# A change to a kernel

A Trainium2 kernel in raw Bass. Each change is traced through the code before it is run; then its result is given, and at the end why.

## The inputs

From the reference program:

~~~python
kernel_name = 'mk_decoder_postln_d1_seqx_r4_547b1c'
~~~

The reference program's inputs, by name, type and shape:

~~~text
x: float32 [2, 1024, 256]
ctx_1024: float32 [2, 77, 256]
mask_1x1xSxS2_ff0: float32 [1, 1, 1024, 77]
L0_attn_norm1_w: float32 [256]
L0_attn_norm2_w: float32 [256]
L0_attn_g_wq: float32 [256, 256]
L0_attn_g_kv_down: float32 [256, 64]
L0_attn_g_k_up: float32 [64, 64]
L0_attn_g_v_up: float32 [64, 64]
L0_attn_g_wo: float32 [256, 256]
L0_attn_l_wq: float32 [256, 256]
L0_attn_l_wk: float32 [256, 64]
L0_attn_l_wv: float32 [256, 64]
L0_attn_l_wo: float32 [256, 256]
L0_xattn_Wq: float32 [256, 256]
L0_xattn_bq: float32 [256]
L0_xattn_Wk: float32 [256, 256]
L0_xattn_bk: float32 [256]
L0_xattn_Wv: float32 [256, 256]
L0_xattn_bv: float32 [256]
L0_xattn_Wo: float32 [256, 256]
L0_xattn_bo: float32 [256]
L0_ffn_router_w: float32 [8, 256]
L0_ffn_gate_w: float32 [8, 1024, 256]
L0_ffn_up_w: float32 [8, 1024, 256]
L0_ffn_down_w: float32 [8, 256, 1024]
~~~

## The kernel

This version passes the check below. Parts that the changes do not touch are left out, as marked.

~~~python
from contextlib import ExitStack
import numpy as np
import concourse.bass as bass
from concourse import mybir
P = 128
NB, S, D = 2, 1024, 256
T = NB * S
NT = T // P
TB = S // P
DC = D // P
H, G, HD = 16, 4, 16
HG = H // G
LAT = 64
WIN = 64
U = 4
NI = NT // U
XB = U // 2
QKV = (H + 2 * G) * HD
QKH = H + G
VW = 3 * HD + 1
BG = NB * G
EPS_RMS, EPS_LN = 1e-6, 1e-5
SCALE = float(HD) ** -0.5
HIDE = -30000.0
F32, F32R = mybir.dt.float32, mybir.dt.float32r
BF16, F16 = mybir.dt.bfloat16, mybir.dt.float16
ALU = mybir.AluOpType
ACT = mybir.ActivationFunctionType
AX = mybir.AxisListType
ds = bass.ds
GLOBAL_UNITS = [(q, k) for q in range(TB) for k in range(q + 1)]
GLOBAL_STEPS = [[(q, k, P) for q, k in GLOBAL_UNITS[n:n + 2]] for n in range(0, len(GLOBAL_UNITS), 2)]
LOCAL_STEPS = [[(q, q, P)] + [(q, q - 1, WIN)] * (q > 0) for q in range(TB)]
STEPS = [GLOBAL_STEPS, LOCAL_STEPS]
DONE = [[max(n for n, step in enumerate(steps) if step[-1][0] >= q and step[0][0] <= q) for q in range(TB)]
        for steps in STEPS]
BASE = [0, BG * len(GLOBAL_STEPS)]
BANKS = 3
SLOTS = 4
RUNS = [[SLOTS, SLOTS, SLOTS, 3, 3], [SLOTS, SLOTS]]
SLOT_OF = [[m for run in runs for m in range(run)] for runs in RUNS]
BANK_OF = [[n % BANKS for n in range(len(steps))] for steps in STEPS]
since = lambda of: [next(d for d in range(1, 17) if of[(n - d) % len(of)] == of[n]) for n in range(len(of))]
BANK_REUSE, SLOT_REUSE = [since(of) for of in BANK_OF], [since(of) for of in SLOT_OF]
CL = 77
CH = H // 2
CS = 2 * U
CLS = 4
LATE = 3
FMAX = float(np.finfo(np.float32).max)
E, FI = 8, 1024
FC = FI // P
FP = FC // 2
BLK = 256
BA = BLK // P
NBLK = (2 * T + E * (BLK - 1)) // BLK
NJ = T // BLK
THIRD = DC * FI
START = CS + 1
def build_decoder(nc, x, wq0, kvdT, kvup, wo0, wq1, wk1, wv1, wo1, n1, n2, rope, tri,
                  ctxT, mask, xwq, xwk, xwv, xwo, xbq, xbk, xbv, xbo, router, experts, small, out):
    ctx = ExitStack()
    with ctx:
        def sb(name, shape, dt=F32):
            return ctx.enter_context(nc.sbuf_tensor(name, shape, dt))
        def sem(name):
            return ctx.enter_context(nc.semaphore(name))
        X = sb("X", [P, NT, D])
# ... lines 69 to 74 left out
        ST = sb("ST", [P, NT, 6])
        MV = sb("MV", [P, NT, 2])
        EB = sb("EB", [P, NBLK], mybir.dt.int32)
        SLOT = sb("SLOT", [P, 2, NT], mybir.dt.uint32)
        CO = sb("CO", [P, 2, NT])
        ONES = sb("ONES", [P, P])
        middle = ExitStack()
        def mb(name, shape, dt=F32):
            return middle.enter_context(nc.sbuf_tensor(name, shape, dt))
        ssq = mb("ssq", [P, NT])
        XN = mb("XN", [P, U, D])
        XT = mb("XT", [P, U, DC, P])
        WX = mb("WX", [P, 4, DC, D])
        ctx_sb = mb("ctx_sb", [P, DC, NB * CL])
        xb = mb("xb", [P, 2, DC])
        BV = mb("BV", [CL, D])
        BO = mb("BO", [P, D])
        KZ = mb("KZ", [P, NB, DC, CH, CL])
        VX = mb("VX", [CL, NB, H, HD + 1])
        MF = mb("MF", [P, NT, CL])
        RW = mb("RW", [P, DC, E])
        LG = mb("LG", [P, NT, E])
        early = ExitStack()
        def eb(name, shape, dt=F32):
            return early.enter_context(nc.sbuf_tensor(name, shape, dt))
        OA = eb("OA", [P, NT, D])
        W = [eb(f"W{l}", [P, DC, QKV]) for l in range(2)]
        WO = [eb(f"WO{l}", [P, DC, D]) for l in range(2)]
# ... lines 103 to 109 left out
        KB = eb("KB", [P, DC, NB * CL])
        RS = eb("RS", [P, 4, U, QKH * HD])
        RAW, SQ = RS[:, 0], RS[:, 1]
# ... lines 113 to 116 left out
        RQ = eb("RQ", [P, U * H, HD])
        RK = eb("RK", [P, U * G, HD])
        QS = eb("QS", [P, U * H, 4, HD], F16)
        KS = eb("KS", [P, U * G, 8, HD], F16)
        QT = eb("QT", [P, H // 2, T], F16)
        KT = eb("KT", [P, 2 * G, T], F16)
        VA = eb("VA", [P, U * G, HD])
        VL = eb("VL", [P, U * G, HD])
        VS = eb("VS", [P, NT * G, VW], BF16)
        PF = RS[:].rearrange("p a u n -> p (a u n)")[:, 0:SLOTS * 1024].rearrange("p (s n) -> p s n", s=SLOTS)
        PL = QS[:].rearrange("p n c d -> p (n c d)")[:, 0:SLOTS * 1024].rearrange("p (s n) -> p s n", s=SLOTS)
        OS = eb("OS", [P, 2, HG, HD])
        OR = eb("OR", [P, 2, HG, 1])
        early.close()
        cross = ExitStack()
        def cb(name, shape, dt=F32):
            return cross.enter_context(nc.sbuf_tensor(name, shape, dt))
        XS = cb("XS", [P, 2, U, D])
        XM = cb("XM", [P, 2, DC, U * P])
        QC = cb("QC", [P, DC, T])
        QG = cb("QG", [P, DC, U * P])
        CLG = cb("CLG", [P, CLS, CH, CL])
        CMX = cb("CMX", [P, 2, CH, 1])
        CPX = cb("CPX", [P, 2, CH, CL])
        CPT = cb("CPT", [CL, CH, P])
        CR = cb("CR", [P, 2, CH, 1])
        OX = cb("OX", [P, NT, D])
        rt = {n: cb(f"rt_{n}", [P, NT, E]) for n in
# ... lines 145 to 147 left out
        SW = cb("SW", [P, NT, 2 * E])
        TOT = cb("TOT", [P, NT, 2 * E])
        GTJ = cb("GTJ", [P, E, NJ])
        LEB = cb("LEB", [P, NBLK, E])
        EBF = cb("EBF", [P, NBLK])
        POSF = cb("POSF", [P, 2, NT])
        cross.close()
        middle.close()
        RAWW = sb("RAWW", [P, 3, THIRD])
        WH = [sb(f"WH{a}", [P, 3, THIRD], F32R) for a in range(2)]
        WL = [sb(f"WL{a}", [P, 3, THIRD], F32R) for a in range(2)]
        XR = sb("XR", [P, 2, BA, D])
        XH = [sb(f"XH{a}", [P, DC, BLK], F32R) for a in range(2)]
        XL = [sb(f"XL{a}", [P, DC, BLK], F32R) for a in range(2)]
        SG = sb("SG", [P, 2, 2, BLK])
        HF = sb("HF", [P, 2, 2, BLK])
        HH = [sb(f"HH{a}", [P, FC, BLK], F32R) for a in range(2)]
        HL = [sb(f"HL{a}", [P, FC, BLK], F32R) for a in range(2)]
        EO = sb("EO", [P, 2, BA, D])
        YB = RAWW[:].rearrange("p w n -> p (w n)")[:, 0:2 * 2 * U * D].rearrange("p (s k u d) -> p s k u d", s=2, k=2, u=U)
        XG = nc.dram_tensor("XG", [NBLK * BLK, D], F32).ap()
        YG = nc.dram_tensor("YG", [NBLK * BLK, D], F32).ap()
        PS = ctx.enter_context(nc.psum_tensor("PS", [P, 8, 512], F32))
# ... lines 171 to 215 left out
        s_ckz = sem("s_ckz")
# ... lines 217 to 221 left out
        s_cqe = sem("s_cqe")
        s_qg = sem("s_qg")
        s_ostage = sem("s_ostage")
        s_cs = sem("s_cs")
# ... lines 226 to 228 left out
        s_cexp = sem("s_cexp")
        s_cpt = sem("s_cpt")
        s_cpe = sem("s_cpe")
        s_cpv = sem("s_cpv")
        s_crec = sem("s_crec")
        s_con = sem("s_con")
        s_cwo = sem("s_cwo")
# ... lines 236 to 239 left out
        s_route = sem("s_route")
# ... lines 241 to 267 left out
        NLOAD = 12 * 16
        NCLOAD = 13 * 16
        NSHARES = 19
        NROUTE = 51
        KZf = KZ[:].rearrange("p b c h k -> p (b c h k)")
        VXf = VX[:].rearrange("k b h d -> k (b h d)")
        own = small_sb[:, 0:CH]
        expert_no = small_sb[:, 8:16]
        block_rows = small_sb[:, 16:16 + E * NJ]
        block_no = small_sb[:, 16 + E * NJ:16 + E * NJ + NBLK]
        before = small_sb[:, 16 + E * NJ + NBLK:]
        NDVE = 5
        NVS = 4
# ... lines 281 to 321 left out
            def load_weights(m):
                e = sp.value_load(EB[0:1, ds(m, 1)], min_val=0, max_val=E - 1)
                for w in range(3):
                    sp.wait_ge(s_wlo, START + m * 3 + w - 2)
                    sp.dma_start(RAWW[:, w, :], experts[ds(e, 1), :, w * THIRD:(w + 1) * THIRD]
                                 .rearrange("a p n -> p (a n)")).then_inc(s_wl[w], 16)
            def load_rows(m, par):
                sp.wait_ge(s_bt, START + m - 1)
                sp.dma_start(XR[:, par], XG[ds(m * BLK, BLK), :].rearrange("(a p) d -> p a d", p=P)).then_inc(s_xbl[par], 16)
# ... lines 331 to 343 left out
        def _(pool):
# ... lines 345 to 356 left out
            def rotate_and_stack(l, i):
# ... lines 358 to 371 left out
                last.then_inc(s_rot2, 1)
                pool.tensor_tensor(VL[:], VA[:], part[0], ALU.subtract).then_inc(s_vs, 1)
                pool.wait_ge(s_vs, START + n * NVS + 2)
                pool.tensor_copy(part[1], VL[:]).then_inc(s_vs, 1)
                pool.wait_ge(s_vs, START + n * NVS + 3)
                pool.tensor_tensor(part[2], VL[:], part[1], ALU.subtract).then_inc(s_vs, 1)
                pool.wait_ge(s_dve, START + n * NDVE + 5)
                pool.tensor_tensor(QS[:, :, 3, :], RQ[:], QS[:, :, 0, :], ALU.subtract).then_inc(s_stack, 1)
            def low_parts(l, it):
                for n, step in enumerate(STEPS[l]):
                    at = BASE[l] + it * len(STEPS[l]) + n
                    cut, cols = low_share(step)
                    pool.wait_ge(s_exp, START + at + 1)
                    pool.wait_ge(s_pv, START + at - SLOT_REUSE[l][n] + 1)
                    pf = PF[:, SLOT_OF[l][n], cut:cols]
                    pool.tensor_tensor(PL[:, SLOT_OF[l][n], cut:cols], pf, high_part(pf), ALU.subtract).then_inc(s_lowp, 1)
            for l in range(2):
                with pool.Fori(0, NI) as i:
                    rotate_and_stack(l, i)
                with pool.Fori(0, BG) as it:
                    low_parts(l, it)
            pool.sem_inc(s_xb, START)
            pool.sem_inc(s_qg, START)
            pool.sem_inc(s_ostage, START)
            with pool.Fori(0, NI // 2) as j:
                for a in range(2):
                    i = j * 2 + a
                    pool.wait_ge(s_xn, START + 4 * NI + i + 1)
                    pool.tensor_tensor(X[:, ds(i * U, U), :], XS[:, a], BO[:].unsqueeze(1).to_broadcast([P, U, D]),
                                       ALU.add).then_inc(s_xb, 1)
            pool.wait_ge(s_cqe, START + NI * DC)
            with pool.Fori(0, NI) as i:
                for u in range(U):
                    pool.wait_ge(s_cs, START + (i - 1) * CS + (u + 1) * DC)
                    pool.tensor_copy(QG[:, :, u * P:(u + 1) * P], QC[:, :, ds((i * U + u) * P, P)]).then_inc(s_qg, 1)
            with pool.Fori(0, NI // 2) as j:
                for a in range(2):
                    i = j * 2 + a
                    pool.wait_ge(s_con, START + (i + 1) * CS)
                    pool.wait_ge(s_xt, START + (5 * NI + i - 1) * XB)
                    pool.tensor_copy(XS[:, a], OX[:, ds(i * U, U), :]).then_inc(s_ostage, 1)
            pool.wait_ge(s_route, NROUTE)
            pool.wait_ge(s_clear, 16 * (NBLK))
            for k in range(2):
                for t in range(NT):
# ... lines 417 to 419 left out
            def store_block(m, par):
                pool.wait_ge(s_eo, START + m + 1)
                pool.dma_start(YG[ds(m * BLK, BLK), :].rearrange("(a p) d -> p a d", p=P), EO[:, par]).then_inc(s_yg, 16)
                pool.wait_ge(s_yg, 16 * m + 16)
                pool.sem_inc(s_eof, 1)
# ... lines 425 to 438 left out
        def _(act):
# ... lines 440 to 443 left out
            act.sem_inc(s_hroot, START)
            act.sem_inc(s_keep, START)
            act.sem_inc(s_dup, START)
            act.sem_inc(s_qe, START)
            act.sem_inc(s_exp, START)
            for s in (s_cqe, s_cexp, s_cpe, s_rle, s_wh, s_bh, s_silu, s_hh, s_eo):
                act.sem_inc(s, START)
            def squares(n, i):
                act.wait_ge(s_ssq, START + n)
                act.activation(RAW.rearrange("p u n -> p (u n)")[:, 0:U * D],
                               X[:, ds(i * U, U), :].rearrange("p u n -> p (u n)"), ACT.Square).then_inc(s_square, 1)
            def stage(l, i):
                act.wait_ge(s_xt, START + ((2 * l + 1) * NI + i) * XB)
                act.copy(XN[:], OA[:, ds(i * U, U), :]).then_inc(s_xn, 1)
            def squares_of_result(i):
                act.wait_ge(s_res, START + i + 1)
                squares(NI + i, i)
            def tiles_out(k, i):
                for v in range(XB):
                    act.wait_ge(s_xt, START + (k * NI + i) * XB + v + 1)
                    act.copy(XT[:, 2 * v:2 * v + 2].rearrange("p u c n -> p (u c n)"), PS[:, v, :]).then_inc(s_xte, 1)
            def project(l, i, tiles):
                n = l * NI + i
                for u in tiles:
                    act.wait_ge(s_proj, START + n * U + u + 1)
                    if u == 0:
                        act.wait_ge(s_rot2, START + n)
                        act.wait_ge(s_hss, START + n)
                        act.wait_ge(s_vs, START + n * NVS)
                    act.copy(RAW[:, u, :], ps_p[:, u, 0:QKH * HD])
                    act.copy(VA[:, u * G:(u + 1) * G, :], ps_p[:, u, QKH * HD:QKV])
                    act.activation(SQ[:, u, :], ps_p[:, u, 0:QKH * HD], ACT.Square).then_inc(s_raw, 1)
            def head_roots(l, i):
                act.wait_ge(s_hss, START + l * NI + i + 1)
                act.activation(sr[:], ss[:], ACT.Sqrt, bias=eps[:, 0:1], scale=1.0 / HD).then_inc(s_hroot, 1)
            def copies(l, i):
                n = l * NI + i
                act.wait_ge(s_dve, START + n * NDVE + 5)
                act.copy(QS[:, :, 1, :], QS[:, :, 0, :])
                act.wait_ge(s_split, START + n + 1)
                k2 = KS[:].rearrange("p n (r c) d -> p n r (c d)", r=4)
                act.copy(k2[:, :, 1:4, :], k2[:, :, 0:1, :].to_broadcast([P, U * G, 3, 2 * HD])).then_inc(s_dup, 1)
            def stacks_out(l, i, tiles):
                for u in tiles:
                    act.wait_ge(s_qkt, START + (l * NI + i) * U + u + 1)
                    act.copy(QT[:, :, ds((i * U + u) * P, P)], ps_q[u % 2]).then_inc(s_qe, 1)
# ... lines 490 to 503 left out
            def exponentials(l, it):
                for n, step in enumerate(STEPS[l]):
                    at = BASE[l] + it * len(STEPS[l]) + n
                    cols = sum(HG * w for _, _, w in step)
                    act.wait_ge(s_score, START + at + 1)
                    act.wait_ge(s_pv, START + at - SLOT_REUSE[l][n] + 1)
                    act.activation(PF[:, SLOT_OF[l][n], 0:cols], ps_s[:, BANK_OF[l][n], 0:cols], ACT.Exp, scale=SCALE).then_inc(s_exp, 1)
# ... lines 511 to 540 left out
            def roots(n):
                act.wait_ge(s_mv, n)
                act.activation(root[:], MV[:, :, 1], ACT.Sqrt, bias=eps[:, 1:2]).then_inc(s_root, 1)
            roots(1)
            with act.Fori(0, NI // 2) as j:
                for a in range(2):
# ... lines 547 to 552 left out
                    for o in range(DC):
                        act.wait_ge(s_cq, START + i * DC + o + 1)
                        act.activation(QC[:, o, ds(i * (U * P), U * P)], PS[:, 2 + o, :], ACT.Identity,
                                       bias=xb[:, 0, o:o + 1]).then_inc(s_cqe, 1)
            def transposed_out(at):
                act.wait_ge(s_cpt, START + at + 1)
                act.copy(CPT[:].rearrange("k h n -> k (h n)"), PS[0:CL, 0:2, :].rearrange("k a n -> k (a n)")).then_inc(s_cpe, 1)
            def cross_group(i, first=False):
                for m in range(CS):
                    at = i * CS + m
                    if not (first and m < LATE - 1):
                        transposed_out(at - LATE + 1)
                    act.wait_ge(s_csub, START + at + 1)
                    act.wait_ge(s_cpt, START + at - 1)
                    act.activation(CPX[:, m % 2], CLG[:, m % CLS], ACT.Exp).then_inc(s_cexp, 1)
            nc.scalar.preload_act_table(ACT.Exp)
            cross_group(0, first=True)
            with act.Fori(1, NI) as i:
                cross_group(i)
            for m in range(LATE - 1):
                transposed_out(NI * CS - LATE + 1 + m)
            with act.Fori(0, NI) as i:
                tiles_out(5, i)
            roots(2)
            with act.Fori(0, NI) as i:
                act.wait_ge(s_xn, START + 5 * NI + i + 1)
                act.copy(X[:, ds(i * U, U), :], XN[:]).then_inc(s_keep, 1)
                tiles_out(6, i)
                act.wait_ge(s_rl, START + i + 1)
                act.copy(LG[:, ds(i * U, U), :], PS[:, 2, 0:U * E].rearrange("p (u e) -> p u e", e=E)).then_inc(s_rle, 1)
            act.wait_ge(s_route, 12)
            act.activation(rc["e"][:], rc["d"][:], ACT.Exp).then_inc(s_gap, 1)
            def high_weights(m, par, w):
                act.wait_ge(s_wl[w], 16 * m + 16)
                if w == 0:
                    act.wait_ge(s_gu, START + (m - 1) * FP)
                if w == 2:
                    act.wait_ge(s_down, START + m - 1)
                act.copy(WH[par][:, w, :], RAWW[:, w, :]).then_inc(s_wh, 1)
            def high_rows(m, par):
                act.wait_ge(s_bt, START + m + 1)
                act.copy(XH[par][:].rearrange("p c n -> p (c n)"), PS[:, 7, :]).then_inc(s_bh, 1)
            def expert_block(m, par, first=False, last=False):
                for q in range(FP):
                    at = m * FP + q
# ... lines 598 to 610 left out
            def block_out(m, par):
                act.wait_ge(s_down, START + m + 1)
                act.wait_ge(s_eof, START + m - 1)
                act.copy(EO[:, par].rearrange("p a d -> p (a d)"), PS[:, 4 + par, :]).then_inc(s_eo, 1)
# ... lines 615 to 628 left out
        def _(dve):
# ... lines 630 to 643 left out
            def sums(n, i):
                dve.wait_ge(s_square, START + n + 1)
                dve.tensor_reduce(ssq[:, ds(i * U, U)], RAW.rearrange("p u n -> p (u n)")[:, 0:U * D]
                                  .rearrange("p (u n) -> p u n", u=U), AX.X, ALU.add).then_inc(s_ssq, 1)
            def statistics(i):
                for u in range(U):
                    last = dve.bn_stats(ST[:, ds(i * U + u, 1), :].rearrange("p a s -> p (a s)"),
                                        X[:, ds(i * U + u, 1), :].rearrange("p a d -> p (a d)"))
                last.then_inc(s_stat, 1)
            def add_product(l, i):
                dve.wait_ge(s_oproj, START + (l * NI + i) * U + U)
                xs = X[:, ds(i * U, U), :]
                dve.tensor_tensor(xs, xs, ps_p[:, :, 0:D], ALU.add).then_inc(s_res, 1)
            def normalise(l, i):
                dve.wait_ge(s_xt, START + (2 * l * NI + i) * XB)
                dve.tensor_tensor(XN[:], X[:, ds(i * U, U), :],
                                  rstd[:, ds(i * U, U)].unsqueeze(2).to_broadcast([P, U, D]), ALU.mult).then_inc(s_xn, 1)
# ... lines 661 to 687 left out
            def split(l, i):
                n = l * NI + i
                step = START + n * NDVE
                dve.wait_ge(s_qkt, START + n * U)
                dve.wait_ge(s_dve, step + 4)
                dve.tensor_copy(KS[:, :, 0, :], RK[:])
                dve.tensor_copy(QS[:, :, 0, :], RQ[:]).then_inc(s_dve, 1)
                dve.wait_ge(s_dve, step + 5)
                dve.tensor_tensor(KS[:, :, 1, :], RK[:], KS[:, :, 0, :], ALU.subtract).then_inc(s_split, 1)
                dve.tensor_tensor(QS[:, :, 2, :], RQ[:], QS[:, :, 0, :], ALU.subtract).then_inc(s_rest, 1)
            def stack_out(l, i, u):
                k4 = KT[:].rearrange("p (g e) t -> p g e t", e=2)
                t = ds((i * U + u) * P, P)
                dve.wait_ge(s_qkt, START + (l * NI + i) * U + u + 1)
                dve.tensor_copy(k4[0:64, :, 0, t], ps_k[u % 2][0:64])
                dve.tensor_copy(k4[64:P, :, 1, t], ps_k[u % 2][64:P]).then_inc(s_ke, 1)
            def attend(l, it, first=False):
                for n, step in enumerate(STEPS[l]):
# ... lines 706 to 714 left out
                    pf = PF[:, SLOT_OF[l][n], 0:cut]
                    dve.tensor_tensor(PL[:, SLOT_OF[l][n], 0:cut], pf, high_part(pf), ALU.subtract).then_inc(s_low, 1)
                    for pair, q in done:
                        divide(l, pair, q)
            def add_parts(l, it, q):
                dve.wait_ge(s_pv, START + BASE[l] + it * len(STEPS[l]) + DONE[l][q] + 1)
                dve.reciprocal(OR[:, q % 2], ps_o[:, q % 2, :, 3 * HD:VW])
                dve.tensor_reduce(OS[:, q % 2], ps_o[:, q % 2, :, 0:3 * HD].rearrange("p h (c d) -> p h d c", c=3),
                                  AX.X, ALU.add).then_inc(s_osum, 1)
            def divide(l, it, q):
                dve.wait_ge(s_osum, START + l * BG * TB + it * TB + q + 1)
                dve.tensor_tensor(OA[:, ds(it // G * TB + q, 1), ds(it % G * (HG * HD), HG * HD)]
                                  .rearrange("p a (h d) -> p (a h) d", h=HG),
                                  OS[:, q % 2], OR[:, q % 2].to_broadcast([P, HG, HD]), ALU.mult).then_inc(s_on, 1)
            def context():
                dve.wait_ge(s_cload, NCLOAD)
                dve.wait_ge(s_ckv, 1)
                for o in range(DC):
                    last = dve.tensor_scalar(KB[:, o, :], PS[:, 6, o * NB * CL:(o + 1) * NB * CL], xb[:, 1, o:o + 1], None, ALU.add)
                for b in range(NB):
                    last = dve.tensor_tensor(VX[:, b, :, 0:HD], PS[0:CL, 7, b * D:(b + 1) * D].rearrange("k (h d) -> k h d", h=H),
                                             BV[:].rearrange("k (h d) -> k h d", h=H), ALU.add)
                last.then_inc(s_ckb, 1)
                dve.wait_ge(s_ckb, 1)
                for b in range(NB):
                    for o in range(DC):
                        last = dve.tensor_tensor(KZ[:, b, o], KB[:, o, b * CL:(b + 1) * CL].unsqueeze(1).to_broadcast([P, CH, CL]),
                                                 own.unsqueeze(2).to_broadcast([P, CH, CL]), ALU.mult)
                dve.tensor_scalar(MF[:], MF[:], FMAX, None, ALU.mult)
                last = dve.memset(VX[:, :, :, HD:HD + 1], 1.0)
                last.then_inc(s_ckz, 1)
            k4 = KT[:].rearrange("p (g e) t -> p g e t", e=2)
            dve.memset(k4[64:P, :, 0, :], 0.0)
            dve.memset(k4[0:64, :, 1, :], 0.0).then_inc(s_zero, 1)
# ... lines 749 to 757 left out
            for l in range(2):
                dve.wait_ge(s_root, START + l + 1)
                dve.reciprocal(rstd[:], root[:]).then_inc(s_rstd, 1)
                dve.wait_ge(s_rstd, START + l + 1)
                normalise(l, 0)
# ... lines 763 to 796 left out
            def means(n):
                dve.wait_ge(s_stat, n * NI)
                for t in range(NT):
                    last = dve.bn_aggr(MV[:, t, :], ST[:, t, :])
                last.then_inc(s_mv, 1)
                dve.wait_ge(s_root, START + 2 + n)
                dve.reciprocal(rstd[:], root[:]).then_inc(s_rstd, 1)
                dve.wait_ge(s_rstd, START + 2 + n)
                dve.wait_ge(s_mv, n)
            def rows(dst, i, u):
                t = i * U + u
                return dve.tensor_scalar(dst, X[:, ds(t, 1), :].rearrange("p a d -> p (a d)"),
                                         MV[:, ds(t, 1), 0], rstd[:, ds(t, 1)], ALU.subtract, ALU.mult)
# ... lines 810 to 818 left out
            def logits(i, m):
                u, a, c, at = m // DC, m % 2, m % CLS, i * CS + m
                dve.wait_ge(s_cs, START + at + 1)
                dve.wait_ge(s_cexp, START + at - CLS + 1)
                ps = PS[:, 4 + 2 * a:6 + 2 * a, 0:CH // 2 * CL].rearrange("p b (h k) -> p b h k", h=CH // 2)
                lg = CLG[:, c].rearrange("p (b h) k -> p b h k", b=2)
                mf = MF[:, ds(i * U + u, 1), :]
                dve.tensor_tensor(lg, ps, mf.unsqueeze(1).to_broadcast([P, 2, CH // 2, CL]), ALU.subtract).then_inc(s_clog, 1)
                dve.wait_ge(s_clog, START + at + 1)
                dve.tensor_reduce(CMX[:, a], CLG[:, c], AX.X, ALU.max).then_inc(s_cmax, 1)
                dve.wait_ge(s_cmax, START + at + 1)
                dve.tensor_tensor(CLG[:, c], CLG[:, c], CMX[:, a].to_broadcast([P, CH, CL]), ALU.subtract).then_inc(s_csub, 1)
            def normalise_step(i, m):
                u, o, a, at = m // DC, m % DC, m % 2, i * CS + m
                dve.wait_ge(s_cpv, START + at + 1)
                ps = PS[:, 2 + o, 0:CH * (HD + 1)].rearrange("p (h d) -> p h d", h=CH)
                dve.reciprocal(CR[:, a], ps[:, :, HD:HD + 1]).then_inc(s_crec, 1)
                dve.wait_ge(s_crec, START + at + 1)
                dve.tensor_tensor(OX[:, ds(i * U + u, 1), o * P:(o + 1) * P].rearrange("p a (h d) -> p (a h) d", h=CH),
                                  ps[:, :, 0:HD], CR[:, a].to_broadcast([P, CH, HD]), ALU.mult).then_inc(s_con, 1)
            def cross_group(i, first=False):
                for m in range(CS):
                    logits(i, m)
                    if m >= LATE:
                        normalise_step(i, m - LATE)
                    elif not first:
                        normalise_step(i - 1, m - LATE + CS)
            cross_group(0, first=True)
            with dve.Fori(1, NI) as i:
                cross_group(i)
            for m in range(CS - LATE, CS):
                normalise_step(NI - 1, m)
            with dve.Fori(0, NI // 2) as j:
                for a in range(2):
# ... lines 853 to 855 left out
                    dve.tensor_tensor(xs, xs, PS[:, 2 + 2 * a:4 + 2 * a, :].rearrange("p b (u d) -> p (b u) d", u=2),
                                      ALU.add).then_inc(s_cres, 1)
                    dve.wait_ge(s_cres, START + i + 1)
                    statistics(i)
# ... lines 860 to 867 left out
            def then(ins):
                count[0] += 1
                ins.then_inc(s_route, 1)
                dve.wait_ge(s_route, count[0])
            te = [P, NT, E]
            dve.wait_ge(s_rle, START + NI)
# ... lines 874 to 924 left out
                then(dve.tensor_tensor(rt["t2"][:], rt[f"one{k + 1}"][:], rt["slot"][:], ALU.mult))
                then(dve.tensor_reduce(POSF[:, k], rt["t2"][:], AX.X, ALU.add))
            then(dve.tensor_copy(SLOT[:], POSF[:]))
            then(dve.tensor_reduce(re["sumw"][:], TOT[:, :, E:2 * E].rearrange("p t e -> p e t"), AX.X, ALU.add))
            then(dve.tensor_scalar(re["one"][:], re["cnt"][:], 1.0, None, ALU.max))
            then(dve.reciprocal(re["inv"][:], re["one"][:]))
            then(dve.tensor_tensor(re["mean"][:], re["sumw"][:], re["inv"][:], ALU.mult))
# ... lines 932 to 935 left out
            def low_weights(m, par, w):
                dve.wait_ge(s_wh, START + m * 3 + w + 1)
                if w == 2:
                    dve.wait_ge(s_down, START + m - 1)
                dve.tensor_tensor(WL[par][:, w, :], RAWW[:, w, :], WH[par][:, w, :].bitcast(F32), ALU.subtract).then_inc(s_wlo, 1)
            def low_rows(m, par):
                dve.wait_ge(s_bh, START + m + 1)
                dve.tensor_tensor(XL[par][:].rearrange("p c n -> p (c n)"), PS[:, 7, :],
                                  XH[par][:].rearrange("p c n -> p (c n)").bitcast(F32), ALU.subtract).then_inc(s_bl, 1)
            def expert_block(m, par, last=False):
                for q in range(FP):
                    at = m * FP + q
                    dve.wait_ge(s_silu, START + at + 1)
                    dve.wait_ge(s_hh, START + at - 1)
                    dve.tensor_tensor(HF[:, q % 2], SG[:, q % 2], PS[:, 2 * (q % 2):2 * (q % 2) + 2, BLK:2 * BLK],
                                      ALU.mult).then_inc(s_hm, 1)
                    if not last and q != 2:
                        low_weights(m + 1, 1 - par, {0: 0, 1: 1, 3: 2}[q])
# ... lines 954 to 956 left out
                    dve.tensor_tensor(HL[par][:, 2 * q:2 * q + 2, :], HF[:, q % 2],
                                      HH[par][:, 2 * q:2 * q + 2, :].bitcast(F32), ALU.subtract).then_inc(s_hl, 1)
                    if q == 2 and not last:
                        low_rows(m + 1, 1 - par)
# ... lines 961 to 990 left out
        def _(pe):
# ... lines 992 to 1003 left out
            def context():
                pe.wait_ge(s_cload, NCLOAD)
                for o in range(DC):
                    for c in range(DC):
                        pe.matmul(PS[:, 6, o * NB * CL:(o + 1) * NB * CL], WX[:, 1, c, o * P:(o + 1) * P], ctx_sb[:, c, :],
                                  start=(c == 0), stop=(c == DC - 1))
                for b in range(NB):
                    for c in range(DC):
                        last = pe.matmul(PS[0:CL, 7, b * D:(b + 1) * D], ctx_sb[:, c, b * CL:(b + 1) * CL], WX[:, 2, c, :],
                                         start=(c == 0), stop=(c == DC - 1))
                last.then_inc(s_ckv, 1)
            def transposes(k, i):
                pe.wait_ge(s_xn, START + k * NI + i + 1)
                transpose_group(k * NI + i, XN)
            def transpose_group(n, rows):
                pe.wait_ge(s_xte, START + n * XB)
                for v in range(XB):
                    for u in (2 * v, 2 * v + 1):
                        for c in range(DC):
                            last = pe.transpose(ps_x[:, u, c * P:(c + 1) * P], rows[:, u, c * P:(c + 1) * P], identF)
                    last.then_inc(s_xt, 1)
            def products(k, i, w, cols, s_done, s_free, free):
                for u in range(U):
                    if u % 2 == 0:
                        pe.wait_ge(s_xte, START + (k * NI + i) * XB + u // 2 + 1)
                    if u == 0:
                        pe.wait_ge(s_free, START + free)
                    for c in range(DC):
                        last = pe.matmul(ps_p[:, u, 0:cols], XT[:, u, c, :], w[:, c, 0:cols],
                                         start=(c == 0), stop=(c == DC - 1))
                    last.then_inc(s_done, 1)
# ... lines 1035 to 1084 left out
            def attend(l, it, last=False):
                for n in range(len(STEPS[l])):
                    if n + BANKS < len(STEPS[l]):
                        scores(l, it, n + BANKS)
                    elif not last:
                        scores(l, it + 1, n + BANKS - len(STEPS[l]))
                    values(l, it, n)
            def head_column(h, w):
                return ((h % 2) * 2 + h // 2) * w
# ... lines 1094 to 1096 left out
                def project(i):
                    pe.wait_ge(s_qe, START + (l * NI + i - 1) * U - 1)
                    pe.wait_ge(s_ke, START + (l * NI + i - 1) * U - 1)
                    transposes(2 * l, i)
                    products(2 * l, i, W[l], QKV, s_proj, s_raw, (l * NI + i) * U)
# ... lines 1102 to 1125 left out
            def cross_scores(i, m):
                u, o, a, n = m // DC, m % DC, m % 2, i * CS + m
                if o == 0:
                    pe.wait_ge(s_qg, START + i * U + u + 1)
                pe.wait_ge(s_clog, START + n - 1)
                for j in range(2):
                    w = CH // 2 * CL
                    last = pe.matmul(PS[:, 4 + 2 * a + j, 0:w], QG[:, o, u * P:(u + 1) * P],
                                     KZf[:, ds(((i // (NI // NB) * DC + o) * 2 + j) * w, w)], start=True, stop=True)
                last.then_inc(s_cs, 1)
            def cross_transposes(i, m):
                n = i * CS + m
                pe.wait_ge(s_cexp, START + n + 1)
                for h in range(CH):
                    last = pe.transpose(PS[0:CL, h // 4, (h % 4) * P:(h % 4 + 1) * P], CPX[:, m % 2, h, :], identF)
                last.then_inc(s_cpt, 1)
            def cross_values(i, m):
                o, n = m % DC, i * CS + m
                pe.wait_ge(s_cpe, START + n + 1)
                pe.wait_ge(s_con, START + n - 1)
                for h in range(CH):
                    last = pe.matmul(PS[:, 2 + o, h * (HD + 1):(h + 1) * (HD + 1)], CPT[:, h, :],
                                     VXf[:, ds((i // (NI // NB) * H + o * CH + h) * (HD + 1), HD + 1)], start=True, stop=True)
                last.then_inc(s_cpv, 1)
            def cross_group(i, first=False):
                for m in range(CS):
                    if m >= LATE:
                        cross_transposes(i, m - LATE)
                    elif not first:
                        cross_transposes(i - 1, m - LATE + CS)
                    cross_scores(i, m)
                    if m >= LATE:
                        cross_values(i, m - LATE)
                    elif not first:
                        cross_values(i - 1, m - LATE + CS)
            pe.wait_ge(s_ckz, 1)
            with pe.Fori(0, NI // 2) as j:
                for a in range(2):
                    i = j * 2 + a
# ... lines 1165 to 1167 left out
                    for o in range(DC):
                        pe.wait_ge(s_cqe, START + (i - 1) * DC + o + 1)
                        for c in range(DC):
                            last = pe.matmul(PS[:, 2 + o, :], WX[:, 0, c, o * P:(o + 1) * P], XM[:, a, c, :],
# ... lines 1172 to 1175 left out
                cross_group(i)
            for m in range(CS - LATE, CS):
                cross_transposes(NI - 1, m)
                cross_values(NI - 1, m)
            pe.wait_ge(s_con, START + NI * CS)
            with pe.Fori(0, NI // 2) as j:
                for a in range(2):
# ... lines 1183 to 1194 left out
            with pe.Fori(0, NI) as i:
# ... lines 1196 to 1203 left out
                last.then_inc(s_rl, 1)
            pe.wait_ge(s_route, NSHARES)
            pe.matmul(PS[:, 3, 0:NT * 2 * E], ONES[:], SW[:].rearrange("p t e -> p (t e)"), start=True, stop=True)
            pe.matmul(PS[:, 4, 0:NT * E], before, SW[:, :, 0:E], start=True, stop=True).then_inc(s_tot, 1)
            def three(into, hs, ls, hm, lm, start, stop):
                pe.matmul(into, hs, hm, start=start, stop=False, skip_group_check=True)
                pe.matmul(into, hs, lm, start=False, stop=False, skip_group_check=True)
                return pe.matmul(into, ls, hm, start=False, stop=stop, skip_group_check=True)
            def block_rows_in(m, par, half):
                pe.wait_ge(s_xbl[par], 16 * half + 16)
                pe.wait_ge(s_bl, START + m)
                for c in range(DC):
                    for a in range(BA):
                        last = pe.transpose(PS[:, 7, (c * BA + a) * P:(c * BA + a + 1) * P],
                                            XR[:, par, a, c * P:(c + 1) * P], identF)
                last.then_inc(s_bt, 1)
            def down(m, par):
                pe.wait_ge(s_hl, START + m * FP + FP)
                pe.wait_ge(s_wlo, START + m * 3 + 3)
                pe.wait_ge(s_eo, START + m - 1)
                for a in range(BA):
                    for f in range(FC):
                        last = three(PS[:, 4 + par, a * D:(a + 1) * D],
                                     HH[par][:, f, a * P:(a + 1) * P], HL[par][:, f, a * P:(a + 1) * P],
                                     WH[par][:, 2, f * D:(f + 1) * D], WL[par][:, 2, f * D:(f + 1) * D],
                                     start=(a == 0 and f == 0), stop=(f == FC - 1))
                last.then_inc(s_down, 1)
# ... lines 1231 to 1256 left out
def low_share(step):
    cols = sum(HG * w for _, _, w in step)
    return cols * 5 // 8, cols
def high_part(a):
    return a.bitcast(BF16).rearrange("p (n two) -> p n two", two=2)[:, :, 1]
def constants():
    f = np.float32
    rope = np.zeros((P, 2, 2, NT, HD), f)
    for l, base in enumerate((1000000.0, 10000.0)):
# ... lines 1266 to 1268 left out
        both = np.stack([np.repeat(c, 2, 1), np.stack([-s, s], -1).reshape(S, HD)])
        both = np.tile(both.reshape(2, TB, P, HD), (1, NB, 1, 1))
# ... lines 1271 to 1274 left out
    small[:, 16:16 + E * NJ] = np.tile(np.arange(NJ) * BLK, E)
# ... lines 1276 to 1284 left out
_OUT = (NB, S, D)
def kernel(**inputs):
# ... lines 1287 to 1310 left out
    args = [nc.dram_tensor(n, v.shape, _mybir.dt.from_np(v.dtype), kind="ExternalInput").ap() for n, v in arrays.items()]
    args.append(nc.dram_tensor("out_0", (T, D), F32, kind="ExternalOutput").ap())
# ... lines 1313 to 1316 left out
~~~

## The check

Each version is built for the chip and then run in the instruction-level simulator with its race detector on. The run must end, and the outputs must be finite and agree with the reference within bounds. A version can fail by a data race, a semaphore race, a deadlock, NaN or inf, wrong values, a read of memory that it has not written, or a refusal by the build. The simulator fills memory that was never written with NaN and refuses most reads of bytes that still belong to an earlier tile.

## Change 1, to the kernel above

~~~diff
--- before.py
+++ after.py
@@ -47,6 +47,7 @@
 CS = 2 * U
 CLS = 4
 LATE = 3
+LATER = 4
 FMAX = float(np.finfo(np.float32).max)
 E, FI = 8, 1024
 FC = FI // P
@@ -90,7 +91,7 @@
         BV = mb("BV", [CL, D])
         BO = mb("BO", [P, D])
         KZ = mb("KZ", [P, NB, DC, CH, CL])
-        VX = mb("VX", [CL, NB, H, HD + 1])
+        VX = mb("VX", [CL, NB * H, VW], BF16)
         MF = mb("MF", [P, NT, CL])
         RW = mb("RW", [P, DC, E])
         LG = mb("LG", [P, NT, E])
@@ -138,7 +139,9 @@
         CLG = cb("CLG", [P, CLS, CH, CL])
         CMX = cb("CMX", [P, 2, CH, 1])
         CPX = cb("CPX", [P, 2, CH, CL])
-        CPT = cb("CPT", [CL, CH, P])
+        CPT = cb("CPT", [CL, 2, CH, P])
+        CPL = cb("CPL", [CL, 2, CH, P], F16)
+        CO3 = cb("CO3", [P, 2, CH, HD])
         CR = cb("CR", [P, 2, CH, 1])
         OX = cb("OX", [P, NT, D])
         rt = {n: cb(f"rt_{n}", [P, NT, E]) for n in
@@ -229,6 +232,7 @@
         s_cexp = sem("s_cexp")
         s_cpt = sem("s_cpt")
         s_cpe = sem("s_cpe")
+        s_cpl = sem("s_cpl")
         s_cpv = sem("s_cpv")
         s_crec = sem("s_crec")
         s_con = sem("s_con")
@@ -269,8 +273,10 @@
         NCLOAD = 13 * 16
         NSHARES = 19
         NROUTE = 51
+        NSLOT = 43
         KZf = KZ[:].rearrange("p b c h k -> p (b c h k)")
-        VXf = VX[:].rearrange("k b h d -> k (b h d)")
+        VXf = VX[:].rearrange("k n v -> k (n v)")
+        VC, VC2 = (OA[0:CL, a:a + 2, :].rearrange("k b (h d) -> k (b h) d", h=H) for a in (0, 2))
         own = small_sb[:, 0:CH]
         expert_no = small_sb[:, 8:16]
         block_rows = small_sb[:, 16:16 + E * NJ]
@@ -391,7 +397,6 @@
                 with pool.Fori(0, BG) as it:
                     low_parts(l, it)
             pool.sem_inc(s_xb, START)
-            pool.sem_inc(s_qg, START)
             pool.sem_inc(s_ostage, START)
             with pool.Fori(0, NI // 2) as j:
                 for a in range(2):
@@ -399,18 +404,21 @@
                     pool.wait_ge(s_xn, START + 4 * NI + i + 1)
                     pool.tensor_tensor(X[:, ds(i * U, U), :], XS[:, a], BO[:].unsqueeze(1).to_broadcast([P, U, D]),
                                        ALU.add).then_inc(s_xb, 1)
-            pool.wait_ge(s_cqe, START + NI * DC)
+            pool.sem_inc(s_cpl, START)
             with pool.Fori(0, NI) as i:
-                for u in range(U):
-                    pool.wait_ge(s_cs, START + (i - 1) * CS + (u + 1) * DC)
-                    pool.tensor_copy(QG[:, :, u * P:(u + 1) * P], QC[:, :, ds((i * U + u) * P, P)]).then_inc(s_qg, 1)
+                for m in range(CS):
+                    at, a = i * CS + m, m % 2
+                    pool.wait_ge(s_cpe, START + at + 1)
+                    pool.wait_ge(s_cpv, START + at - 1)
+                    pool.tensor_tensor(CPL[:, a].rearrange("k h n -> k (h n)"), CPT[:, a].rearrange("k h n -> k (h n)"),
+                                       high_part(CPT[:, a].rearrange("k h n -> k (h n)")), ALU.subtract).then_inc(s_cpl, 1)
             with pool.Fori(0, NI // 2) as j:
                 for a in range(2):
                     i = j * 2 + a
                     pool.wait_ge(s_con, START + (i + 1) * CS)
                     pool.wait_ge(s_xt, START + (5 * NI + i - 1) * XB)
                     pool.tensor_copy(XS[:, a], OX[:, ds(i * U, U), :]).then_inc(s_ostage, 1)
-            pool.wait_ge(s_route, NROUTE)
+            pool.wait_ge(s_route, NSLOT)
             pool.wait_ge(s_clear, 16 * (NBLK))
             for k in range(2):
                 for t in range(NT):
@@ -444,6 +452,7 @@
             act.sem_inc(s_hroot, START)
             act.sem_inc(s_keep, START)
             act.sem_inc(s_dup, START)
+            act.sem_inc(s_qg, START)
             act.sem_inc(s_qe, START)
             act.sem_inc(s_exp, START)
             for s in (s_cqe, s_cexp, s_cpe, s_rle, s_wh, s_bh, s_silu, s_hh, s_eo):
@@ -554,23 +563,34 @@
                         act.wait_ge(s_cq, START + i * DC + o + 1)
                         act.activation(QC[:, o, ds(i * (U * P), U * P)], PS[:, 2 + o, :], ACT.Identity,
                                        bias=xb[:, 0, o:o + 1]).then_inc(s_cqe, 1)
-            def transposed_out(at):
+            def transposed_out(at, a):
                 act.wait_ge(s_cpt, START + at + 1)
-                act.copy(CPT[:].rearrange("k h n -> k (h n)"), PS[0:CL, 0:2, :].rearrange("k a n -> k (a n)")).then_inc(s_cpe, 1)
-            def cross_group(i, first=False):
+                act.wait_ge(s_cpv, START + at - 1)
+                act.copy(CPT[:, a].rearrange("k h n -> k (h n)"), PS[0:CL, 0:2, :].rearrange("k a n -> k (a n)")).then_inc(s_cpe, 1)
+            def queries(i, u):
+                act.wait_ge(s_cs, START + (i - 1) * CS + (u + 1) * DC)
+                act.copy(QG[:, :, u * P:(u + 1) * P], QC[:, :, ds((i * U + u) * P, P)]).then_inc(s_qg, 1)
+            def cross_group(i, first=False, last=False):
                 for m in range(CS):
                     at = i * CS + m
+                    if m % DC == 0 and m >= DC and not last:
+                        queries(i + 1, m // DC - 1)
                     if not (first and m < LATE - 1):
-                        transposed_out(at - LATE + 1)
+                        transposed_out(at - LATE + 1, (m - LATE + 1) % 2)
                     act.wait_ge(s_csub, START + at + 1)
                     act.wait_ge(s_cpt, START + at - 1)
                     act.activation(CPX[:, m % 2], CLG[:, m % CLS], ACT.Exp).then_inc(s_cexp, 1)
             nc.scalar.preload_act_table(ACT.Exp)
+            for u in range(U):
+                queries(0, u)
             cross_group(0, first=True)
-            with act.Fori(1, NI) as i:
+            queries(1, U - 1)
+            with act.Fori(1, NI - 1) as i:
                 cross_group(i)
+                queries(i + 1, U - 1)
+            cross_group(NI - 1, last=True)
             for m in range(LATE - 1):
-                transposed_out(NI * CS - LATE + 1 + m)
+                transposed_out(NI * CS - LATE + 1 + m, (m - LATE + 1) % 2)
             with act.Fori(0, NI) as i:
                 tiles_out(5, i)
             roots(2)
@@ -732,7 +752,7 @@
                 for o in range(DC):
                     last = dve.tensor_scalar(KB[:, o, :], PS[:, 6, o * NB * CL:(o + 1) * NB * CL], xb[:, 1, o:o + 1], None, ALU.add)
                 for b in range(NB):
-                    last = dve.tensor_tensor(VX[:, b, :, 0:HD], PS[0:CL, 7, b * D:(b + 1) * D].rearrange("k (h d) -> k h d", h=H),
+                    last = dve.tensor_tensor(VC[:, b * H:(b + 1) * H, :], PS[0:CL, 7, b * D:(b + 1) * D].rearrange("k (h d) -> k h d", h=H),
                                              BV[:].rearrange("k (h d) -> k h d", h=H), ALU.add)
                 last.then_inc(s_ckb, 1)
                 dve.wait_ge(s_ckb, 1)
@@ -741,8 +761,15 @@
                         last = dve.tensor_tensor(KZ[:, b, o], KB[:, o, b * CL:(b + 1) * CL].unsqueeze(1).to_broadcast([P, CH, CL]),
                                                  own.unsqueeze(2).to_broadcast([P, CH, CL]), ALU.mult)
                 dve.tensor_scalar(MF[:], MF[:], FMAX, None, ALU.mult)
-                last = dve.memset(VX[:, :, :, HD:HD + 1], 1.0)
-                last.then_inc(s_ckz, 1)
+                part = [VX[:, :, c * HD:(c + 1) * HD] for c in range(3)]
+                dve.memset(VX[:, :, 3 * HD:VW], 1.0)
+                dve.tensor_copy(part[0], VC).then_inc(s_ckz, 1)
+                dve.wait_ge(s_ckz, 1)
+                dve.tensor_tensor(VC2, VC, part[0], ALU.subtract).then_inc(s_ckz, 1)
+                dve.wait_ge(s_ckz, 2)
+                dve.tensor_copy(part[1], VC2).then_inc(s_ckz, 1)
+                dve.wait_ge(s_ckz, 3)
+                dve.tensor_tensor(part[2], VC2, part[1], ALU.subtract).then_inc(s_ckz, 1)
             k4 = KT[:].rearrange("p (g e) t -> p g e t", e=2)
             dve.memset(k4[64:P, :, 0, :], 0.0)
             dve.memset(k4[0:64, :, 1, :], 0.0).then_inc(s_zero, 1)
@@ -831,22 +858,24 @@
             def normalise_step(i, m):
                 u, o, a, at = m // DC, m % DC, m % 2, i * CS + m
                 dve.wait_ge(s_cpv, START + at + 1)
-                ps = PS[:, 2 + o, 0:CH * (HD + 1)].rearrange("p (h d) -> p h d", h=CH)
-                dve.reciprocal(CR[:, a], ps[:, :, HD:HD + 1]).then_inc(s_crec, 1)
+                ps = PS[:, 2 + o, 0:CH * VW].rearrange("p (h v) -> p h v", h=CH)
+                dve.reciprocal(CR[:, a], ps[:, :, 3 * HD:VW])
+                dve.tensor_reduce(CO3[:, a], ps[:, :, 0:3 * HD].rearrange("p h (c d) -> p h d c", c=3),
+                                  AX.X, ALU.add).then_inc(s_crec, 1)
                 dve.wait_ge(s_crec, START + at + 1)
                 dve.tensor_tensor(OX[:, ds(i * U + u, 1), o * P:(o + 1) * P].rearrange("p a (h d) -> p (a h) d", h=CH),
-                                  ps[:, :, 0:HD], CR[:, a].to_broadcast([P, CH, HD]), ALU.mult).then_inc(s_con, 1)
+                                  CO3[:, a], CR[:, a].to_broadcast([P, CH, HD]), ALU.mult).then_inc(s_con, 1)
             def cross_group(i, first=False):
                 for m in range(CS):
                     logits(i, m)
-                    if m >= LATE:
-                        normalise_step(i, m - LATE)
+                    if m >= LATER:
+                        normalise_step(i, m - LATER)
                     elif not first:
-                        normalise_step(i - 1, m - LATE + CS)
+                        normalise_step(i - 1, m - LATER + CS)
             cross_group(0, first=True)
             with dve.Fori(1, NI) as i:
                 cross_group(i)
-            for m in range(CS - LATE, CS):
+            for m in range(CS - LATER, CS):
                 normalise_step(NI - 1, m)
             with dve.Fori(0, NI // 2) as j:
                 for a in range(2):
@@ -925,6 +954,7 @@
                 then(dve.tensor_tensor(rt["t2"][:], rt[f"one{k + 1}"][:], rt["slot"][:], ALU.mult))
                 then(dve.tensor_reduce(POSF[:, k], rt["t2"][:], AX.X, ALU.add))
             then(dve.tensor_copy(SLOT[:], POSF[:]))
+            assert count[0] == NSLOT
             then(dve.tensor_reduce(re["sumw"][:], TOT[:, :, E:2 * E].rearrange("p t e -> p e t"), AX.X, ALU.add))
             then(dve.tensor_scalar(re["one"][:], re["cnt"][:], 1.0, None, ALU.max))
             then(dve.reciprocal(re["inv"][:], re["one"][:]))
@@ -1140,12 +1170,15 @@
                     last = pe.transpose(PS[0:CL, h // 4, (h % 4) * P:(h % 4 + 1) * P], CPX[:, m % 2, h, :], identF)
                 last.then_inc(s_cpt, 1)
             def cross_values(i, m):
-                o, n = m % DC, i * CS + m
+                o, a, n = m % DC, m % 2, i * CS + m
                 pe.wait_ge(s_cpe, START + n + 1)
+                pe.wait_ge(s_cpl, START + n + 1)
                 pe.wait_ge(s_con, START + n - 1)
                 for h in range(CH):
-                    last = pe.matmul(PS[:, 2 + o, h * (HD + 1):(h + 1) * (HD + 1)], CPT[:, h, :],
-                                     VXf[:, ds((i // (NI // NB) * H + o * CH + h) * (HD + 1), HD + 1)], start=True, stop=True)
+                    for part, p in enumerate((high_part(CPT[:, a, h, :]), CPL[:, a, h, :])):
+                        last = pe.matmul(PS[:, 2 + o, h * VW:(h + 1) * VW], p,
+                                         VXf[:, ds((i // (NI // NB) * H + o * CH + h) * VW, VW)],
+                                         start=(h == 0 and part == 0), stop=True, skip_group_check=True)
                 last.then_inc(s_cpv, 1)
             def cross_group(i, first=False):
                 for m in range(CS):
@@ -1154,11 +1187,11 @@
                     elif not first:
                         cross_transposes(i - 1, m - LATE + CS)
                     cross_scores(i, m)
-                    if m >= LATE:
-                        cross_values(i, m - LATE)
+                    if m >= LATER:
+                        cross_values(i, m - LATER)
                     elif not first:
-                        cross_values(i - 1, m - LATE + CS)
-            pe.wait_ge(s_ckz, 1)
+                        cross_values(i - 1, m - LATER + CS)
+            pe.wait_ge(s_ckz, 4)
             with pe.Fori(0, NI // 2) as j:
                 for a in range(2):
                     i = j * 2 + a
@@ -1176,7 +1209,8 @@
                 cross_group(i)
             for m in range(CS - LATE, CS):
                 cross_transposes(NI - 1, m)
-                cross_values(NI - 1, m)
+                cross_values(NI - 1, m - 1)
+            cross_values(NI - 1, CS - 1)
             pe.wait_ge(s_con, START + NI * CS)
             with pe.Fori(0, NI // 2) as j:
                 for a in range(2):
~~~

### Trace

1. The diff in order.
- `LATER = 4` is new.
- `VX` becomes [77, 32, 49] BF16.
- `CPT` gains two slots; `CPL` (F16) and `CO3` are new in the cross region; semaphore `s_cpl` is new.
- `NSLOT = 43`; `VXf` is re-flattened; `VC`, `VC2` are views of `OA`.
- Pool loses the `QG` copies and gains `CPL` subtractions; its scatter waits `s_route` 43 instead of 51.
- ACT takes over `QG` through `queries`; `transposed_out` picks a `CPT` slot and waits `s_cpv`.
- DVE `context` splits values into three BF16 parts, with `s_ckz` reaching 4; `normalise_step` sums three parts and runs 4 steps late.
- PE `cross_values` does two matmuls per head, waits `s_cpl`, and runs 4 steps late, while `cross_transposes` stays 3 late.

2. Value split. `VC` is written under `VC[:, b * H:(b + 1) * H, :]`, closed by `s_ckb`. `tensor_copy(part[0], VC)` takes `s_ckz` to 1, `VC2` to 2, `part[1]` to 3, `part[2]` to 4, each behind its own wait. The ones column is a memset issued before those. PE waits `s_ckz` 4. The `OA` view merges legally: b step 256 equals 16 heads of 16. The call site of `context` is left out, but `KB` already lies in the same early region. Nothing printed contradicts the use.

3. Operands. `high_part(CPT[:, a, h, :])` is [77, 128] BF16 at step 2; `CPL` is F16; `VXf` slices are 49 BF16 columns. Pool touches only SBUF in the new subtraction. Eight heads of 49 make 392 fp32 columns, within one 2 KiB bank. `start` is true only for h 0, part 0. By the Trainium skill's PSUM page a first matmul clears the written bits of the whole bank, so later heads overwrite first and then add. The values are right.

4. Queries on ACT. Does `queries(0, u)` read `QC` before ACT's own write has landed, now that the `s_cqe` wait is gone? PE's projection for (3, 1) waits `s_cqe` at START + 2*2 + 2, and ACT waits on `s_cq` for that projection before its last `QC` write. Groups 0 to 2 have therefore landed before `queries(0, 0)`. Group 3 is read only when `queries(3, u)` runs in group 2, many semaphore round trips later. `QG` reuse waits `s_cs` START + (i-1)*8 + (u+1)*2, the two score steps that read that slot.

5. `CPT` and `CPL` slots. The write for step at waits `s_cpv` START + at - 1, so values of at - 2 are complete. Those values waited `s_cpl` START + at - 1, so Pool's read of slot at - 2 is complete too. Slot parity in `(m - LATE + 1) % 2` equals step parity because CS is 8.

6. `s_con` and banks 2, 3. `cross_values` of n waits `s_con` START + n - 1, so normalise steps through n - 2 are done, the last user of that bank. `CO3[:, a]` is ready by `s_crec`, attached after the reciprocal on the same queue; its reuse is two steps later on DVE.

7. Transposes, banks 0 and 1. These have one buffer: PE writes `PS[0:CL, h // 4, ...]` and ACT reads `PS[0:CL, 0:2, :]`. Who holds `cross_transposes` of k+1 until `transposed_out` of k has read? Before the change, PE iteration k+3 was transposes(k), scores(k+3), values(k), and `pe.wait_ge(s_cpe, START + n + 1)` in values(k) ordered the read before transposes(k+1) in iteration k+4.
After the change, iteration k+3 is transposes(k), scores(k+3), values(k-1). That values call waits `s_cpe` START + k, which proves only `transposed_out` of k - 1. The next PE instruction group is transposes(k+1).

8. Other possible orderings for that pair, with k = 0. PE iteration 3 issues transposes(0), scores(3) and no values, since m is below LATER in the first group. Iteration 4 begins with transposes(1), whose only wait is `s_cexp` START + 2, that is exponentials 0 and 1.
ACT's order is exp(0), exp(1), transposed_out(0), exp(2). Exp(1) stands in front of transposed_out(0), so its increment says nothing of the copy.
scores(3) waits `s_clog` START + 2, which is logits of steps 0 and 1 on DVE. Its `s_qg` wait is skipped because o is 1.
So after transposes(0) completes, ACT may start reading banks 0 and 1 while PE needs only the two score matmuls before it writes those banks again.

9. A middle trip, k = 10. Values(9) waits `s_cpe` START + 10, `s_cpl` START + 10 and `s_con` START + 8. Pool's CPL of 9 follows copy 9, not copy 10. Normalise(7) is on DVE behind logits(11), which waits for exp(7). scores(13) waits logits through step 11. Transposes(11) waits exp(11), and ACT runs exp(11) before transposed_out(10). None of these reaches copy 10.
Queries do not help either: those needed by scores up to step 13 sit on ACT before transposed_out(10), in group 0. The tail repeats it: transposes(6), values(5), transposes(7), with copy 6 not proved before transposes(7).

10. Consequence. The Trainium skill's PSUM page says a TensorE write and a ScalarE read on one bank and quadrant raise a collision unless a semaphore keeps them apart. Both touch banks 0 and 1, partitions 0 to 76. Values read late could also be wrong, but the unordered pair comes first.

11. Deadlock. transposed_out(at-2) waits transposes(at-2), in PE iteration at+1, which needs exp(at-2). Its `s_cpv` wait is for values through at-4, in PE iteration at. scores(at+1) comes after transposes(at-2) on PE and does not hold it. Logits(at) needs exp(at-4). No cycle appears.

12. Scatter at `NSLOT`. `SLOT` is the instruction counted just before the new assert. Four printed steps and four left-out lines after it agree with 51. The waits of SP before it loads over the routing buffers are left out, so whether it still waits for 51 stays open. Space: `VX` grows by 960 B; the cross region grows by 9216 B but is visibly shorter than the early one; no total can be formed.

13. The weighing. The pair in steps 7 to 9 is unordered from the first group onward: transposes ran on with lag 3 while the `s_cpe` wait that protected banks 0 and 1 moved away with `cross_values` to lag 4. It is met early in the cross phase, before the routing doubt. The forecast is a data race in PSUM banks 0 and 1 between `cross_transposes` of k+1 and `transposed_out` of k.

Verdict before the run: it fails with a data race (chance of passing: 5 in 100).

### Result

The version failed with a data race.

~~~text
PsumBankConflict: PSUM bank conflict (core 0): PE WRITE(PS) and the earlier Activation READ(PS) both use PSUM bank 0, partitions 0-31, and nothing orders them: the earlier instruction is Activation instruction #435 and engine PE is only synchronized with Activation instructions through #433.
Prior Instruction I-1813 : ACT TensorCopy wait:S[s_cpv]>=8 out=[dt.float32@CPT_set:[[2048, 77], [1, 1024]]] in=[dt.float32@PS_set:[[4096, 77], [1, 1024]]]  update:S[s_cpe]++1
Current Instruction I-7772 :  PE Matmult wait:S[s_cexp]>=11 out=[dt.float32@PS_set:[[4096, 77], [1, 128]]] in=[dt.float32@tri_sb_set+384:[[512, 128], [1, 128]], dt.float32@CPX_set+616:[[1232, 128], [1, 77]]] start_tensor_calc=True stop_tensor_calc=True is_transpose=True tile_size=(128, 128) tile_position=(0, 0) 
Prior Instruction Traceback:
  File
~~~

## Trying a fix

Steps 7 and 8 found it: with START = 9, the Activation read's s_cpv>=8 marks transposed_out of step 0, and PE's s_cexp>=11 marks cross_transposes of step 1. The writer itself needs s_cpe at START + n, which also covers the loop and the tail.

~~~diff
--- before.py
+++ after.py
@@ -1166,4 +1166,5 @@
             def cross_transposes(i, m):
                 n = i * CS + m
+                pe.wait_ge(s_cpe, START + n)
                 pe.wait_ge(s_cexp, START + n + 1)
                 for h in range(CH):
~~~

Copies 0 to n - 1 now finish before transposes of n; n = 0 needs only the initial START. Copy n - 1 needs transposes of n - 1, values through n - 3, and, through ACT's order, exponentials and scores through n, all earlier on PE, so no cycle forms. No space is added. The shifted cross-region addresses and the left-out loads near NSLOT could still hide a second fault, a moderate risk. Chance of passing: 79 in 100.

The patched version passed the check.

The pass confirms that `pe.wait_ge(s_cpe, START + n)` orders each transpose group behind the previous copy; the patched version was not run on a chip. The patch cures the fault and keeps the change. It gives up the overlap of transposes n with copy n - 1, which one buffer in banks 0 and 1 cannot allow. No second fault showed in the check. The forecast's doubt about the loads near `NSLOT` rests on left-out lines.

## Why change 1 failed

The rule comes from the Trainium skill's PSUM page: a TensorE write and a ScalarE read of one bank and quadrant must be ordered.

Before the change, the `s_cpe` wait at START + n + 1 in `cross_values(i, m - LATE)` stood just before the next transposes and kept them behind the copy.

A run on a chip could be harmed if the two accesses overlap in time: that page says colliding accesses raise `PSUM_COLLISION` and readers mostly get wrong data.

The trace in hindsight. Steps 7 and 8 decided it, and step 8's pair, copy 0 against transposes(1), is exactly the reported one.

Step 8 is incomplete in "ACT's order is exp(0), exp(1), transposed_out(0), exp(2)": at m = 2 `queries(1, 0)` is issued between exp(1) and the copy. The conclusion stands, as that instruction adds no order on the copy.

Step 4 closes group 3's `QC` read on "many semaphore round trips later", a guess that quotes no closing line. Step 12 left the routing wait open. The patched version keeps both pieces of code and passes, which settles them for the simulator only. Step 2 rested on the left-out call site of `context`, and step 12's space view on partly left-out buffers.

To carry over. When a pipeline stage is moved to a larger lag, list every wait inside it and check which other stage relied on it; here the single-buffered PSUM banks 0 and 1 were protected only by the `s_cpe` wait in `cross_values`.
